# A change to a kernel

A Trainium2 kernel in raw Bass. Each change is traced through the code before it is run; then its result is given, and at the end why.

## The inputs

From the reference program:

~~~python
kernel_name = 'mk_gnn_ffn_d1_gnn_r8_e10ea5'
~~~

The reference program's inputs, by name, type and shape:

~~~text
x: float32 [3750, 256]
src: int32 [120000]
dst: int32 [120000]
edge_type_8: int32 [120000]
L0_gnn_conv_weights: float32 [8, 4, 256, 64]
L0_gnn_attn_l: float32 [8, 4, 64]
L0_gnn_attn_r: float32 [8, 4, 64]
L0_gnn_h_bias: float32 [256]
L0_ffn_Wr: float32 [256, 8]
L0_ffn_br: float32 [8]
L0_ffn_ln_g: float32 [8, 256]
L0_ffn_ln_b: float32 [8, 256]
L0_ffn_W1: float32 [8, 256, 1024]
L0_ffn_b1: float32 [8, 1024]
L0_ffn_W2: float32 [8, 1024, 256]
L0_ffn_b2: float32 [8, 256]
~~~

## The kernel

This version passes the check below. Parts that the changes do not touch are left out, as marked.

~~~python
from contextlib import ExitStack
import numpy as np
import concourse.bass as bass
import concourse.mybir as mybir
F32 = mybir.dt.float32
I32 = mybir.dt.int32
U32 = mybir.dt.uint32
ALU = mybir.AluOpType
ACT = mybir.ActivationFunctionType
AX = mybir.AxisListType
P = 128
N_NODES = 3750
N_EDGES = 120000
D = 256
HEADS = 4
HD = D // HEADS
RELS = 8
EXPERTS = 8
HID = 1024
TILES = -(-N_NODES // P)
ROWS = TILES * P
KD = D // P
KH = HID // P
FW = D + HEADS
UNIT = 128
BLK = 2
EBLOCKS = -(-N_EDGES // (BLK * UNIT))
CHUNK_ROWS = (EBLOCKS + 1) * BLK
PAIRS = EBLOCKS + TILES - 1
GB = 16
GU = GB * BLK
assert GU * HEADS == P
SIZES = [8] + [GB] * ((PAIRS - 18) // GB) + [10]
SHORT = GB - SIZES[0]
GROUPS = len(SIZES)
BASES = [sum(SIZES[:g]) for g in range(GROUPS)]
assert sum(SIZES) == PAIRS and all(n % 2 == 0 and 0 < n <= GB for n in SIZES)
QUAD = 4
BIG = 1.0e38
EPS = 1e-5
SLOPE = 0.2
GBUFS = 3
AHEAD = 3
LBP = 67
LBJ = EBLOCKS // LBP
assert LBP * LBJ == EBLOCKS
SLOT_TILE = 256
UNITS = (2 * N_NODES + EXPERTS * (P - 1)) // P
N_BIG = (-(-2 * N_NODES // P) - EXPERTS + 1) // 2
N_SMALL = UNITS - 2 * N_BIG
HALVES_OF = [2, 2, 1] * (N_BIG // 2) + [1] * (N_SMALL - N_BIG // 2)
STEPS_E = len(HALVES_OF)
assert (-(-2 * N_NODES // P) - EXPERTS) % 2 == 1 and N_BIG % 2 == 0 and sum(HALVES_OF) == UNITS and HALVES_OF.count(2) == N_BIG
REGION = ROWS + P
REGION_U = REGION // P
PAD_ROW = EXPERTS * REGION
NO_ROW = PAD_ROW + P
SLOTS = NO_ROW + 2 * P
IN_LAST = N_NODES - (TILES - 1) * P
W_BUFS = 3
DW = D + 2
E1_G = KD * HID
E1_B = E1_G + KD
E1_B1 = E1_B + KD
E1_W = E1_B1 + KH
C_ID, C_IOTA, C_MASKU, C_SELH, C_IOTA8, C_MASKB, C_THR, C_NUMBER, C_TILE, C_SELHT, C_TRI, C_HEAD, C_SLOT = (
    0, 128, 256, 288, 292, 300, 333, 362, 363, 392, 520, 648, 656)
C_NODE = C_SLOT + N_BIG
C_AWAY = C_NODE + 1
C_W = C_AWAY + 2
def constants():
# ... lines 72 to 76 left out
    c[:, C_SELH:C_SELH + HEADS] = p[:, None] % HEADS == np.arange(HEADS)[None, :]
    c[:, C_IOTA8:C_IOTA8 + RELS] = np.arange(RELS)[None, :]
    c[:, C_MASKB:C_MASKB + GB] = p[:, None] // (HEADS * BLK) == np.arange(GB)[None, :]
    c[:, C_NUMBER] = p
    c[:, C_THR:C_THR + TILES - 1] = P * (np.arange(TILES - 1)[None, :] + 1)
# ... lines 82 to 91 left out
def pair_numbers():
    n = np.full((GROUPS, GB), PAIRS, np.float32)
    for g in range(GROUPS):
        n[g, :SIZES[g]] = BASES[g] + np.arange(SIZES[g])
    return np.broadcast_to(n.reshape(1, GROUPS * GB), (TILES - 1, GROUPS * GB))
class Chain:
    def __init__(self, eng, sem):
        self.eng, self.sem, self.base, self.n = eng, sem, 0, 0
    def start(self, base):
        self.base, self.n = base, 0
    def __call__(self, ins):
        ins.then_inc(self.sem, 1)
        self.n += 1
        self.eng.wait_ge(self.sem, self.base + self.n)
def wait_apart(pool, sem, value, carrier):
    pool.wait_ge(sem, value)
    pool.sem_inc(carrier, 1)
def mean_var(dve, step, stats, mean, var):
    even, odd = stats[:, :, 1], stats[:, :, 4]
    dve.tensor_tensor(mean, even, odd, ALU.subtract)
    step(dve.tensor_tensor(var, stats[:, :, 2], stats[:, :, 5], ALU.add))
    step(dve.scalar_tensor_tensor(mean, mean, 0.25, mean, ALU.mult, ALU.mult))
    step(dve.scalar_tensor_tensor(var, var, 1.0 / D, mean, ALU.mult, ALU.add))
    step(dve.tensor_tensor(mean, even, odd, ALU.add))
    step(dve.tensor_scalar(mean, mean, 0.5, None, ALU.mult))
def load_records(sp, sb, edges, meta, g, landed, of=range(GB)):
    edge_rows = edges.rearrange("t h c e -> (t h) (c e)")
    for b in of:
        at = sp.value_load(sb["pair_row"][0:1, bass.ds(g, 1), b], min_val=0, max_val=(CHUNK_ROWS - BLK) * HEADS)
        sp.dma_start(meta[b * BLK * HEADS:(b + 1) * BLK * HEADS], edge_rows[bass.ds(at, BLK * HEADS), :]).then_inc(landed, 16)
def records_to_rows(dve, sb, meta, rows, g, ready, value):
    dst, src, typ = (meta[:, k * UNIT:(k + 1) * UNIT] for k in range(3))
    dve.scalar_tensor_tensor(rows[:, 0], src, float(RELS), typ, ALU.mult, ALU.add)
    dve.tensor_copy(rows[:, 2], typ)
    dve.tensor_scalar(rows[:, 1], dst, sb["tile_off"][:, bass.ds(g, 1)], None, ALU.add).then_inc(ready, 1)
    dve.wait_ge(ready, value)
def record_marks(dve, sb, rows, g, r):
    cat, reset = sb["cat"], sb["reset"]
    dve.tensor_scalar(cat[:, r, 2:4], rows[:, 1, 0:UNIT:UNIT - 1], 64.0, sb["tile_of"][:, bass.ds(g, 1)], ALU.mult, ALU.add)
    dve.tensor_copy(cat[:, r, 4:5], rows[:, 1, 0:1])
    dve.memset(reset[:, r, 0:UNIT + 1:UNIT], 0.0)
    return dve.tensor_tensor(reset[:, r, 1:UNIT], rows[:, 1, 1:UNIT], rows[:, 1, 0:UNIT - 1], ALU.not_equal)
def scale_marks(dve, sb, r):
    return dve.tensor_scalar(sb["reset"][:, r, 1:UNIT], sb["reset"][:, r, 1:UNIT], -BIG, None, ALU.mult)
def type_column(dve, sb, ps, r):
    iota8 = sb["cst"][:, C_IOTA8:C_IOTA8 + RELS]
    return dve.tensor_tensor(sb["typeT"][:, r], ps[:, 2 * P:3 * P:HEADS].unsqueeze(2).to_broadcast([P, GU, RELS]),
                             iota8.unsqueeze(1).to_broadcast([P, GU, RELS]), ALU.is_equal)
def index_columns(dve, sb, ps, r):
    dve.tensor_copy(sb["idxT"][:, r], ps[:, 0:P:HEADS])
    return dve.tensor_scalar(sb["ndlT"][:, r], ps[:, P:2 * P:HEADS], -1.0, None, ALU.mult)
def node_stage(nc, sb, x, conv, conv_t, attn, attn_rows, edges, numbers_dram, feats, slots_x, cst_dram, bias, xb_dram):
    with ExitStack() as ctx:
        def t(name, shape, dt=F32):
            return ctx.enter_context(nc.sbuf_tensor(name, shape, dt))
        def sem(name):
            return ctx.enter_context(nc.semaphore(name))
        W = D + 2 * HEADS
        BUFS = 3
        LEAD = 3
        BATCHES = ((0, LEAD + 1), (LEAD + 1, 14), (14, TILES))
        JOBS = [(i, pair) for pair in range(4) for i in range(LEAD)] + [(i, pair) for i in range(LEAD, TILES) for pair in range(4)]
        LAST_JOB = [max(n for n, job in enumerate(JOBS) if job[0] == i) for i in range(TILES)]
        xs = t("x_rows", [P, TILES, D])
        xb = t("x_biased", [P, TILES, D])
        bias_all = t("bias_all", [P, D])
        wext = t("wext", [P, KD, RELS, W])
        wt = t("wt", [P, KD, 2, D])
        attn_c = t("attn_c", [P, KD, RELS * 2])
        attn_d = t("attn_d", [P, KD, 4, HEADS])
        attn_all = t("attn_all", [P, 3, 2, 2, D])
# ... lines 163 to 170 left out
        pad_row = t("pad_row", [P, DW])
        frow = t("frow", [P, LEAD, RELS, FW])
        steps = TILES - 1
        last_i = t("last_i", [LBP, LBJ, 1], I32)
# ... lines 175 to 178 left out
        stair = t("stair", [steps, 1])
        numbers = t("numbers", [steps, GROUPS * GB])
        passed = t("passed", [steps, GROUPS * GB])
        at_pair = t("at_pair", [P, GROUPS, GB])
        row = t("row", [1, GROUPS * GB])
        meta = t("meta_n", [P, 2, 3 * UNIT], I32)
        rows = t("rows_n", [P, 3, UNIT])
        psF = ctx.enter_context(nc.psum_tensor("psF", [P, BUFS, 2, 512], F32))
        psT = ctx.enter_context(nc.psum_tensor("psT", [P, 512], F32))
        psW = ctx.enter_context(nc.psum_tensor("psW", [P, 512], F32))
        assert GROUPS * GB <= 512
        cst_in, attn_in, last_in = sem("cst_in"), sem("attn_in"), sem("last_in")
        wt_in, w_in = sem("wt_in"), [sem(f"w_in{pair}") for pair in range(4)]
# ... lines 192 to 208 left out
        ident = cst[:, C_ID:C_ID + P]
        feats_tiles = feats.rearrange("(n r) w -> n (r w)", r=RELS)
        x_tiles = x.rearrange("(t p) f -> p t f", p=P)
        last_of = edges[0:EBLOCKS * BLK].rearrange("(p j k) h c e -> p j k h c e", j=LBJ, k=BLK)[:, :, BLK - 1, 0, 0, UNIT - 1:UNIT]
        PLAN0 = 8
        COLUMNS = [PLAN0 + 7 + 4 * g for g in range(AHEAD)]
        def on_act(n):
            return n < 16 or n % 2 == 0
        def act_done(n):
            return sum(on_act(m) for m in range(n + 1))
        def dve_done(n):
            return n + 1 - act_done(n)
        def evacuate(eng, copy, mine, done, jobs):
            for n in jobs:
                if not mine(n):
                    continue
                i, pair = JOBS[n]
                q = i % LEAD
                if i >= LEAD:
                    eng.wait_ge(row_stored[q], 16 * (i // LEAD))
                eng.wait_ge(pair_ready, n + 1)
                copy(frow[:, q, 2 * pair:2 * pair + 2], psF[:, n % BUFS, :, 0:FW])
                copy(er_sb[:, i].rearrange("p (h r) -> p r h", r=RELS)[:, 2 * pair:2 * pair + 2],
                     psF[:, n % BUFS, :, FW:W]).then_inc(done, 1)
        with nc.Block() as block:
            @block.sync
            def _(sp):
# ... lines 236 to 239 left out
                for pair in range(4):
                    of = slice(2 * pair, 2 * pair + 2)
                    if pair == 0:
                        for k in range(KD):
                            sp.dma_start(wt[:, k], conv_t[k * P:(k + 1) * P, :].rearrange("p (r c) -> p r c", r=2)).then_inc(wt_in, 16)
                    else:
                        sp.dma_start(attn_all[:, pair - 1].rearrange("p r s c -> p (r s c)"),
                                     attn_rows[pair - 1:pair, :].to_broadcast([P, 4 * D])).then_inc(rows_in[pair - 1], 16)
                    for k in range(KD):
                        sp.dma_start(wext[:, k, of, 0:D], conv[k * P:(k + 1) * P, :].rearrange("p (r c) -> p r c", r=RELS)[:, of]).then_inc(
                            w_in[pair], 16)
                for b, (lo, hi) in enumerate(BATCHES[1:], 1):
# ... lines 252 to 256 left out
                for i in range(TILES):
                    if i == TILES - 1:
                        early = LAST_JOB[i] - 1
                        sp.wait_ge(copied_act, act_done(early))
                        sp.wait_ge(copied_dve, dve_done(early))
                        sp.dma_start(feats_tiles[i * P:(i + 1) * P, 0:(RELS - 2) * FW],
                                     frow[:, i % LEAD, 0:RELS - 2].rearrange("p r w -> p (r w)")).then_inc(part_stored, 16)
                    sp.wait_ge(copied_act, act_done(LAST_JOB[i]))
                    if dve_done(LAST_JOB[i]):
# ... lines 266 to 290 left out
            def _(pool):
                pool.memset(acc[:], 0.0).then_inc(acc_zero, 1)
                pool.wait_ge(bias_in, 16)
                for b, (lo, hi) in enumerate(BATCHES):
                    pool.wait_ge(x_in[b], 16)
                    pool.wait_ge(std_ready, b + 1)
                    for i in range(lo, hi):
                        ins = pool.tensor_tensor(xb[:, i], xs[:, i], bias_all[:], ALU.add)
                    ins.then_inc(xb_ready, 1)
            @block.vector
            def _(dve):
                step = Chain(dve, v_step)
                def norms(b):
                    lo, hi = BATCHES[b]
                    dve.wait_ge(x_in[b], 16)
                    for i in range(lo, hi):
                        ins = dve.bn_stats(stats[:, i], xs[:, i])
                    step(ins)
                    mean_var(dve, step, stats[:, lo:hi], mean[:, lo:hi], std[:, lo:hi])
                    dve.sem_inc(var_ready, 1)
                def scales(b):
                    lo, hi = BATCHES[b]
                    dve.wait_ge(std_ready, b + 1)
                    step(dve.reciprocal(rstd[:, lo:hi], std[:, lo:hi]))
                def normalise(i):
                    if i >= 2:
                        dve.wait_ge(xT_ready, i - 1)
                    dve.tensor_scalar(xh[:, i % 2], xs[:, i], mean[:, i:i + 1], rstd[:, i:i + 1],
                                      ALU.subtract, ALU.mult).then_inc(xh_ready, 1)
                def count_blocks():
                    dve.wait_ge(last_in, 32)
                    step(dve.tensor_copy(last_f[:], last_i[:].rearrange("p j o -> p (j o)")))
                    step(dve.tensor_tensor(below[:], last_f[:].unsqueeze(2).to_broadcast([LBP, LBJ, steps]),
                                           cst[0:LBP, C_THR:C_THR + steps].unsqueeze(1).to_broadcast([LBP, LBJ, steps]),
                                           ALU.is_lt))
                    dve.tensor_reduce(belows[:], below[:].rearrange("p j d -> p d j"), AX.X, ALU.add).then_inc(counts_ready, 1)
                def pass_pairs():
                    dve.wait_ge(counted, 1)
                    step(dve.tensor_tensor(stair[:], psW[0:steps, 0:1], cst[0:steps, C_NUMBER:C_NUMBER + 1], ALU.add))
                    dve.tensor_scalar(passed[:], numbers[:], stair[:], None, ALU.is_gt).then_inc(passed_ready, 1)
                def place_pairs():
                    dve.wait_ge(placed, 1)
                    flat = sb["pair_tile"][:].rearrange("p g b -> p (g b)")
                    dve.tensor_copy(flat, psW[0:1, 0:GROUPS * GB])
                    step(dve.tensor_tensor(row[:], numbers[0:1], psW[0:1, 0:GROUPS * GB], ALU.subtract))
                    dve.tensor_scalar(sb["pair_row"][:].rearrange("p g b -> p (g b)"), row[:], float(BLK * HEADS), None,
                                      ALU.mult).then_inc(pairs_ready, 1)
                    step(dve.tensor_tensor(at_pair[:], psW[:, 0:GROUPS * GB].rearrange("p (g b) -> p g b", b=GB),
                                           cst[:, C_MASKB:C_MASKB + GB].unsqueeze(1).to_broadcast([P, GROUPS, GB]), ALU.mult))
                    step(dve.tensor_reduce(sb["tile_of"][:], at_pair[:], AX.X, ALU.add))
                    step(dve.tensor_scalar(sb["tile_off"][:], sb["tile_of"][:], -float(P), None, ALU.mult))
                def rows_of(g):
                    dve.wait_ge(meta_in[g], 16 * GB)
                    if g:
                        dve.wait_ge(rowsT_ready, g)
                    records_to_rows(dve, sb, meta[:, g % 2], rows, g, rows_ready, g + 1)
                    step(record_marks(dve, sb, rows, g, g))
                    scale_marks(dve, sb, g)
                def columns_of(g):
                    dve.wait_ge(rowsT_ready, g + 1)
                    type_column(dve, sb, psW, g)
                    index_columns(dve, sb, psW, g)
                def first_logit_columns():
                    dve.wait_ge(fold_ready, 1)
                    for k in range(KD):
                        ins = dve.tensor_copy(wext[:, k, 0:2, D:W], psW[:, k * 16:k * 16 + 16].rearrange("p (r c) -> p r c", r=2))
                    ins.then_inc(w_ready, 1)
# ... lines 358 to 395 left out
                for i in range(LEAD, TILES):
# ... lines 397 to 399 left out
                    if i + 2 < TILES:
                        normalise(i + 2)
                    evacuate(dve, dve.tensor_copy, lambda n: not on_act(n), copied_dve, range(4 * i, 4 * i + 4))
                    if i == PLAN0 - 3:
                        count_blocks()
# ... lines 405 to 414 left out
                def deviation(b):
                    lo, hi = BATCHES[b]
                    act.wait_ge(var_ready, b + 1)
                    act.activation(std[:, lo:hi], std[:, lo:hi], ACT.Sqrt, bias=eps[:]).then_inc(std_ready, 1)
                def turned(i):
                    act.wait_ge(xT_ready, i + 1)
                    act.copy(xT[:, i % LEAD].rearrange("p k c -> p (k c)"), psT[:, 0:D]).then_inc(xT_copied, 1)
# ... lines 422 to 438 left out
            def _(pe):
                def turn(i):
                    pe.wait_ge(xh_ready, i + 1)
                    if i >= 1:
                        pe.wait_ge(xT_copied, i)
                    for k in range(KD):
                        ins = pe.transpose(psT[:, k * P:(k + 1) * P], xh[:, i % 2, k * P:(k + 1) * P], ident)
                    ins.then_inc(xT_ready, 1)
                def fold():
                    pe.wait_ge(wt_in, 16 * KD)
                    for k in range(KD):
                        for r in range(2):
                            at = k * 16 + r * 2 * HEADS
                            for c in range(KD):
                                ins = pe.matmul(psW[:, at:at + 2 * HEADS], wt[:, c, r, k * P:(k + 1) * P],
                                                attn_d[:, c, 2 * r:2 * r + 2].rearrange("p a h -> p (a h)"),
                                                start=c == 0, stop=c == KD - 1)
                    ins.then_inc(fold_ready, 1)
                def features(n):
                    i, pair = JOBS[n]
                    if n >= BUFS:
                        if on_act(n - BUFS):
                            pe.wait_ge(copied_act, act_done(n - BUFS))
                        else:
                            pe.wait_ge(copied_dve, dve_done(n - BUFS))
                    for j in range(2):
                        for k in range(KD):
                            ins = pe.matmul(psF[:, n % BUFS, j, 0:W], xT[:, i % LEAD, k], wext[:, k, 2 * pair + j],
                                            start=k == 0, stop=k == KD - 1)
                    ins.then_inc(pair_ready, 1)
# ... lines 469 to 484 left out
                for i in range(LEAD, TILES):
# ... lines 486 to 499 left out
                    if i == PLAN0:
                        pe.wait_ge(passed_ready, 1)
                        pe.matmul(psW[:, 0:GROUPS * GB], ones[0:steps, :], passed[:], start=True, stop=True).then_inc(placed, 1)
def edge_stage(nc, sb, edges, feats):
    with ExitStack() as ctx:
        def t(name, shape, dt=F32):
            return ctx.enter_context(nc.sbuf_tensor(name, shape, dt))
        def psum(name, shape):
            return ctx.enter_context(nc.psum_tensor(name, shape, F32))
        def sem(name):
            return ctx.enter_context(nc.semaphore(name))
# ... lines 511 to 517 left out
        rows = t("rows", [P, 3, UNIT])
        reset, cat, idxT, ndlT, typeT = sb["reset"], sb["cat"], sb["idxT"], sb["ndlT"], sb["typeT"]
        gath = t("gath", [P, GBUFS, GU, FW])
        hot = t("hot", [P, GBUFS, GU, P])
        hotT = t("hotT", [P, 2, QUAD * P])
        er_all = t("er_all", [P, GU * RELS * HEADS // 2])
        er_e = t("er_e", [P, GU, HEADS])
        e_sb = t("e_sb", [P, 2, P])
        seg = t("seg", [P, 2, UNIT])
# ... lines 527 to 536 left out
        BANKS = 4
        psOT = psum("psOT", [P, 512])
        psE = psum("psE", [P, 512])
        psS = psum("psS", [P, 512])
        psA = psum("psA", [P, 512])
        psP = psum("psP", [P, BANKS, 512])
        S_ET, S_LV, S_YZ, S_PHI, S_DT = 0, 128, 288, 352, 356
        SLOTS_Q = GU // QUAD
        LAG = 3
        PQ = QUAD // BLK
# ... lines 547 to 556 left out
        def quads(g):
            if not isinstance(g, int):
                return SLOTS_Q
            return SIZES[g] // PQ if 0 <= g < GROUPS else 0
        def pairs_before(g):
            return BASES[g] if isinstance(g, int) else g * GB - SHORT
        def quads_before(g):
            return BASES[g] // PQ if isinstance(g, int) else g * SLOTS_Q - SHORT // PQ
        def bank(g, b, r):
            return ((BASES[g] if isinstance(g, int) else GB * r - SHORT) + b) % BANKS
        def landed(g, r, n):
            if isinstance(g, int):
                return 16 * BLK * sum(SIZES[r:g + 1:GBUFS])
            return 16 * BLK * GB * (n + 1) - (16 * BLK * SHORT if r == 0 else 0)
        def freed(g, j):
            if isinstance(g, int):
                return BASES[g - GBUFS] + min(PQ * j + PQ, SIZES[g - GBUFS])
            return pairs_before(g - GBUFS) + PQ * j + PQ
        def each_period(eng, body, first, last_loop):
            for g in range(first):
                body(g, g % GBUFS, g // GBUFS)
            loops = (last_loop + 1 - first) // GBUFS
            with eng.Fori(0, loops) as i:
                for k in range(first, first + GBUFS):
                    body(i * GBUFS + k, k % GBUFS, i + k // GBUFS)
            for g in range(first + GBUFS * loops, GROUPS + 1):
                body(g, g % GBUFS, g // GBUFS)
        def there(g):
            return not isinstance(g, int) or 0 <= g < GROUPS
        LAST_LOOP = GROUPS - 4
        with nc.Block() as block:
            @block.sync
            def _(sp):
                load_records(sp, sb, edges, meta, AHEAD, meta_in)
                def period(g, r, n):
                    if there(g + AHEAD + 1):
                        sp.wait_ge(rows_ready, g + 1)
                        load_records(sp, sb, edges, meta, g + AHEAD + 1, meta_in)
                each_period(sp, period, 2, GROUPS - AHEAD - 2)
            @block.gpsimd
            def _(pool):
                def gather_features(g, r, n):
                    if not there(g):
                        return
                    if not isinstance(g, int) or g >= AHEAD:
                        wait_apart(pool, idx_ready, g - (AHEAD - 1), carrier)
                    for j in range(quads(g)):
                        if not isinstance(g, int) or g >= GBUFS:
                            wait_apart(pool, sum_ready, freed(g, j), carrier)
                        for u in range(j * QUAD, (j + 1) * QUAD):
                            pool.indirect_dma_start(gath[:, r, u], None, feats,
                                                    bass.IndirectOffsetOnAxis(ap=idxT[:, r, u:u + 1], axis=0)).then_inc(gath_in[r], 16)
                each_period(pool, gather_features, GBUFS + 1, GROUPS - 2)
            @block.vector
            def _(dve):
                step = Chain(dve, v_step)
                def meta_rows(g, r):
                    dve.wait_ge(meta_in, 16 * GB * (g - (AHEAD - 1)))
                    records_to_rows(dve, sb, meta, rows, g, rows_ready, g - (AHEAD - 1))
                    step(record_marks(dve, sb, rows, g, r))
                    scale_marks(dve, sb, r)
                def meta_columns(g, r):
                    dve.wait_ge(rowsT_ready, g - (AHEAD - 1))
                    step(type_column(dve, sb, psS, r))
                    index_columns(dve, sb, psS, r).then_inc(idx_ready, 1)
                def pick_right(g, r, b):
                    half = GU // 2
                    us = slice(b * half, (b + 1) * half)
                    dve.wait_ge(er_done, quads_before(g) + min(quads(g), (b + 1) * SLOTS_Q // 2))
                    all4 = er_all[:].rearrange("p (u h r) -> p u h r", u=half, r=RELS)
                    step(dve.tensor_tensor(all4, psE[:].rearrange("p (u h r) -> p u h r", r=RELS, h=HEADS),
                                           typeT[:, r, us].unsqueeze(2).to_broadcast([P, half, HEADS, RELS]), ALU.mult))
                    dve.tensor_reduce(er_e[:, us], all4, AX.X, ALU.add).then_inc(picked, 1)
                    if b == 0:
                        dve.wait_ge(picked, g * 2 + 1)
                def logits(g, r, n):
                    dve.wait_ge(picked, g * 2 + 2)
                    dve.wait_ge(gath_in[r], landed(g, r, n))
                    e0 = e_sb[:, 0].rearrange("p (u h) -> p u h", h=HEADS)
                    step(dve.tensor_tensor(e0, gath[:, r, :, D:FW], er_e[:], ALU.add))
                    dve.scalar_tensor_tensor(e_sb[:, 1], e_sb[:, 0], SLOPE, e_sb[:, 0], ALU.mult, ALU.max).then_inc(e_ready, 1)
                def chunk_maxima(g, r):
                    fwd, bwd = reset[:, r, 0:UNIT], reset[:, r, UNIT:0:-1]
                    dve.wait_ge(eT_ready, g + 1)
                    step(dve.tensor_tensor_scan(seg[:, 0], fwd, psS[:, S_ET:S_ET + UNIT], -BIG, ALU.add, ALU.max))
                    step(dve.tensor_tensor_scan(seg[:, 1, ::-1], bwd, seg[:, 0, ::-1], -BIG, ALU.add, ALU.max))
                    step(dve.tensor_copy(cat[:, r, 0:2], seg[:, 1, 0:UNIT:UNIT - 1]))
                    dve.tensor_tensor(spread[:], cat[:, r].unsqueeze(2).to_broadcast([P, 5, GU]),
                                      masku.unsqueeze(1).to_broadcast([P, 5, GU]), ALU.mult).then_inc(spread_ready, 1)
                def chain_maxima(g):
                    lf, ll, kf, kl, fp = (psS[0:HEADS, S_LV + k * GU:S_LV + (k + 1) * GU] for k in range(5))
                    k_last, r_last = lv[:, 0], lv[:, 1]
                    go_on, no_go, single, both, m_first, tail = (lv[:, k] for k in range(2, 8))
                    used = SIZES[g] * BLK if isinstance(g, int) else GU
                    dve.wait_ge(lv_ready, g + 1)
                    step(dve.tensor_copy(k_last[:, 1:GU + 1], kl))
                    dve.tensor_scalar(first_hot[:], iota[0:HEADS, :], fp[:, 0:1], None, ALU.is_equal)
                    step(dve.tensor_tensor(go_on[:, 0:GU], kf, k_last[:, 0:GU], ALU.is_equal))
                    dve.tensor_tensor(single[:, 0:GU], kf, k_last[:, 1:GU + 1], ALU.is_equal)
                    step(dve.tensor_scalar(no_go[:, 0:GU], go_on[:, 0:GU], 1.0, BIG, ALU.subtract, ALU.mult))
                    step(dve.tensor_scalar(single[:, 0:GU], single[:, 0:GU], 1.0, BIG, ALU.subtract, ALU.mult))
                    step(dve.tensor_tensor(both[:, 0:GU], no_go[:, 0:GU], single[:, 0:GU], ALU.min))
                    step(dve.tensor_tensor_scan(r_last[:, 1:GU + 1], both[:, 0:GU], ll, r_last[:, 0:1], ALU.add, ALU.max))
                    step(dve.tensor_tensor(m_first[:, 0:GU], r_last[:, 0:GU], no_go[:, 0:GU], ALU.add))
                    step(dve.tensor_tensor(m_first[:, 0:GU], m_first[:, 0:GU], lf, ALU.max))
                    dve.tensor_copy(tail[:, GU - 1:GU], r_last[:, GU:GU + 1])
                    step(dve.tensor_tensor(tail[:, 0:GU - 1], m_first[:, 1:GU], no_go[:, 1:GU], ALU.add))
                    step(dve.tensor_tensor(tail[:, 0:GU - 1], tail[:, 0:GU - 1], r_last[:, 1:GU], ALU.max))
# ... lines 665 to 669 left out
                    dve.tensor_scalar(phi_diag[:], ident[0:HEADS, 0:HEADS], phi_log[:], None, ALU.mult).then_inc(yz_ready, 1)
                    dve.tensor_copy(k_last[:, 0:1], k_last[:, used:used + 1])
                    step(dve.tensor_copy(r_last[:, 0:1], r_last[:, used:used + 1]))
                def shifts(g, r):
                    fwd, bwd = reset[:, r, 0:UNIT], reset[:, r, UNIT:0:-1]
                    dve.wait_ge(yzT_ready, g + 1)
                    step(dve.tensor_tensor(yz_all[:], psS[:, S_YZ:S_YZ + 2 * GU].rearrange("p (y u) -> p y u", y=2),
                                           masku.unsqueeze(1).to_broadcast([P, 2, GU]), ALU.mult))
                    step(dve.tensor_reduce(yz_col[:], yz_all[:], AX.X, ALU.add))
                    step(dve.tensor_tensor_scan(seg[:, 0], fwd, seg[:, 1], yz_col[:, 0:1], ALU.add, ALU.max))
                    step(dve.tensor_tensor_scan(seg[:, 1, ::-1], bwd, seg[:, 0, ::-1], yz_col[:, 1:2], ALU.add, ALU.max))
                    dve.tensor_tensor(dn[:], psS[:, S_ET:S_ET + UNIT], seg[:, 1], ALU.subtract).then_inc(dn_ready, 1)
                def load_tiles(g, j):
                    if j >= quads(g):
                        return None
                    at = []
                    for b in range(PQ * j, PQ * j + PQ):
                        d = dve.value_load(pair_tile[0:1, bass.ds(g, 1), b], min_val=0, max_val=TILES - 1)
                        at.append(acc[:, bass.ds(d, 1), :].rearrange("p a w -> p (a w)"))
                    return at
                def scale(g, r, j):
                    if j >= quads(g):
                        return
                    feat = gath[:, r, j * QUAD:(j + 1) * QUAD, 0:D].rearrange("p u (h d) -> p u h d", h=HEADS)
                    alpha = psA[:, r * P + j * QUAD * HEADS:r * P + (j + 1) * QUAD * HEADS].rearrange("p (u h) -> p u h", h=HEADS)
                    dve.tensor_tensor(feat, feat, alpha.unsqueeze(3).to_broadcast([P, QUAD, HEADS, HD]),
                                      ALU.mult).then_inc(scaled, 1)
                def add(g, j, r, into):
                    if j >= quads(g):
                        return
                    for b in range(PQ * j, PQ * j + PQ):
                        dve.wait_ge(sum_ready, pairs_before(g) + b + 1)
                        dve.tensor_tensor(into[b % PQ], into[b % PQ], psP[:, bank(g, b, r), 0:FW], ALU.add).then_inc(sum_used, 1)
                        dve.wait_ge(sum_used, pairs_before(g) + b + 1)
                def carry_over(g, into):
                    dve.tensor_tensor(into[:, D:FW], into[:, D:FW], phi[:], ALU.mult)
                    feat = into[:, 0:D].rearrange("p (h d) -> p h d", h=HEADS)
                    step(dve.tensor_tensor(feat, feat, phi[:].unsqueeze(2).to_broadcast([P, HEADS, HD]), ALU.mult))
                dve.memset(lv[:, 0, 0:1], -1.0)
                step(dve.memset(lv[:, 1, 0:1], -BIG))
                step(dve.memset(lv[:, 5, GU:GU + 1], 0.0))
                used = SIZES[0] * BLK
                assert used == GU // 2
                dve.memset(gath[:, 0, used:, D:FW], 0.0)
                dve.memset(er_e[:, used:], 0.0)
                pick_right(0, 0, 0)
                dve.sem_inc(picked, 1)
                logits(0, 0, 0)
                STEPS = 29
                prologue = []
                def period(g, r, n):
                    if not there(g):
                        return
                    if not isinstance(g, int) or 1 <= g <= LAST_LOOP + 1:
                        if not prologue:
                            prologue.append(step.base + step.n)
                        step.start(prologue[0] + (g - 1) * STEPS)
                    a, ra, rn = g - 1, (r - 1) % GBUFS, (r + 1) % GBUFS
                    sums2, sums3 = load_tiles(a, 2), load_tiles(a, 3)
                    add(a, 2, ra, sums2)
                    scale(a, ra, 4)
                    chunk_maxima(g, r)
                    add(a, 3, ra, sums3)
                    scale(a, ra, 5)
                    sums4 = load_tiles(a, 4)
                    chain_maxima(g)
                    if there(g + 1):
                        pick_right(g + 1, rn, 0)
                    add(a, 4, ra, sums4)
                    scale(a, ra, 6)
                    scale(a, ra, 7)
                    sums5, sums6 = load_tiles(a, 5), load_tiles(a, 6)
                    shifts(g, r)
                    add(a, 5, ra, sums5)
                    add(a, 6, ra, sums6)
                    dve.wait_ge(exp_ready, g + 1)
                    scale(g, r, 0)
                    sums7, sums0 = load_tiles(a, 7), load_tiles(g, 0)
                    if there(g + AHEAD):
                        meta_rows(g + AHEAD, r)
                    add(a, 7, ra, sums7)
                    carry_over(g, sums0[0])
                    scale(g, r, 1)
# ... lines 753 to 761 left out
                    if there(g + 1):
                        logits(g + 1, rn, n if r < GBUFS - 1 else n + 1)
                    assert isinstance(g, int) or step.n == STEPS, step.n
                each_period(dve, period, 2, LAST_LOOP)
                last, r = GROUPS - 1, (GROUPS - 1) % GBUFS
# ... lines 767 to 770 left out
            def _(act):
                def one_hot(g, r, j):
                    if j >= quads(g):
                        return
                    if j == 0 and (not isinstance(g, int) or g >= AHEAD):
                        act.wait_ge(idx_ready, g - (AHEAD - 1))
                    if not isinstance(g, int) or g >= GBUFS:
                        act.wait_ge(sum_ready, freed(g, j))
                    for k in range(QUAD):
# ... lines 780 to 785 left out
                def copy(g, j):
                    if j >= quads(g):
                        return
                    act.wait_ge(hotT_ready, quads_before(g) + j + 1)
                    act.copy(hotT[:, j % 2], psOT[:]).then_inc(hotT_copied, 1)
# ... lines 791 to 799 left out
                def period(g, r, n):
                    if not there(g):
                        return
                    for s in range(SLOTS_Q):
# ... lines 804 to 809 left out
                        if s + 3 < SLOTS_Q:
                            one_hot(g + 1, (r + 1) % GBUFS, s + 3)
                        else:
                            one_hot(g + 2, (r + 2) % GBUFS, s + 3 - SLOTS_Q)
                        if s + 2 < SLOTS_Q:
                            copy(g + 1, s + 2)
                        else:
                            copy(g + 2, s + 2 - SLOTS_Q)
                each_period(act, period, 3, LAST_LOOP)
            @block.tensor
            def _(pe):
                def meta_rows(g):
                    pe.wait_ge(rows_ready, g - (AHEAD - 1))
                    for k in range(3):
                        ins = pe.transpose(psS[:, k * P:(k + 1) * P], rows[:, k], ident)
                    ins.then_inc(rowsT_ready, 1)
                def turn(g, r, j):
                    if j >= quads(g):
                        return
                    pe.wait_ge(hot_ready, quads_before(g) + j + 1)
                    if j or not isinstance(g, int) or g > 0:
                        pe.wait_ge(hotT_copied, quads_before(g) + j)
                    for k in range(QUAD):
                        ins = pe.transpose(psOT[:, k * P:(k + 1) * P], hot[:, r, j * QUAD + k], ident)
                    ins.then_inc(hotT_ready, 1)
                def right_logits(g, j):
                    if not 0 <= j < quads(g):
                        return
                    W = RELS * HEADS
# ... lines 839 to 845 left out
                    for k in range(QUAD):
                        u = j * QUAD + k
                        ins = pe.matmul(psE[:, u * W % 512:u * W % 512 + W], hotT[:, j % 2, k * P:(k + 1) * P],
                                        tables[k // BLK], start=True, stop=True)
                    ins.then_inc(er_done, 1)
                def total(g, r, j):
                    if j >= quads(g):
                        return
                    pe.wait_ge(scaled, quads_before(g) + j + 1)
                    for b in range(PQ * j, PQ * j + PQ):
                        if not isinstance(g, int) or pairs_before(g) + b >= BANKS:
                            pe.wait_ge(sum_used, pairs_before(g) + (b - BANKS + 1))
                        for u in range(b * BLK, (b + 1) * BLK):
                            ins = pe.matmul(psP[:, bank(g, b, r), 0:FW], hot[:, r, u], gath[:, r, u],
                                            start=u % BLK == 0, stop=u % BLK == BLK - 1)
                        ins.then_inc(sum_ready, 1)
                for j in range(SLOTS_Q):
# ... lines 863 to 869 left out
                def period(g, r, n):
                    if not there(g):
                        return
                    def slot(s):
                        if s + 2 < SLOTS_Q:
                            turn(g + 1, (r + 1) % GBUFS, s + 2)
                        else:
                            turn(g + 2, (r + 2) % GBUFS, s + 2 - SLOTS_Q)
                        if s + 1 < SLOTS_Q:
# ... lines 879 to 881 left out
                        if s < SLOTS_Q - LAG:
                            total(g - 1, (r - 1) % GBUFS, s + LAG)
                        else:
                            total(g, r, s - (SLOTS_Q - LAG))
                    pe.wait_ge(e_ready, g + 1)
# ... lines 887 to 908 left out
def route_stage(nc, sb, xb, wr, br, slots_x, experts1, experts2, b2, out):
    with ExitStack() as ctx:
        def t(name, shape, dt=F32):
            return ctx.enter_context(nc.sbuf_tensor(name, shape, dt))
        def sem(name):
            return ctx.enter_context(nc.semaphore(name))
        BT = 6
        NB = TILES // BT
        assert BT * NB == TILES
        E = EXPERTS
        cst, acc = sb["cst"], sb["acc"]
# ... lines 920 to 947 left out
        whole = t("whole", [1, E], I32)
        units = t("units", [1, E])
        pairs = t("pairs", [1, E])
        ends = t("ends", [1, 2, E])
# ... lines 952 to 958 left out
        psT = ctx.enter_context(nc.psum_tensor("psT_r", [P, 2, 512], F32))
        psL = ctx.enter_context(nc.psum_tensor("psL", [P, 512], F32))
        psC = ctx.enter_context(nc.psum_tensor("psC_r", [P, 512], F32))
# ... lines 962 to 971 left out
        C_END = E * BT
        def batch(b):
            return slice(b * BT, b * BT + BT)
# ... lines 975 to 998 left out
                def deviation(b):
                    act.wait_ge(var_ready, b + 1)
                    act.activation(std[:], std[:], ACT.Sqrt).then_inc(std_ready, 1)
                def normalise(b, i, k, to):
                    return act.activation(to, xs[:, b * BT + i], ACT.Identity, bias=off[:, b % 2, k, i:i + 1],
                                          scale=scl[:, b % 2, k, i:i + 1])
                def turned(n):
                    act.wait_ge(xtT_ready, n + 1)
                    act.copy(xtT[:, n % 2].rearrange("p k c -> p (k c)"), psT[:, n % 2, 0:D]).then_inc(xtT_copied, 1)
# ... lines 1008 to 1056 left out
                def mean_of_edges(b):
                    part = acc[:, batch(b), 0:D].rearrange("p t (h d) -> p t h d", h=HEADS)
                    return dve.tensor_tensor(part, part, rden[:, batch(b)].unsqueeze(3).to_broadcast([P, BT, HEADS, HD]), ALU.mult)
                def moments(b):
                    dve.wait_ge(x_in[b], 16)
                    step(dve.tensor_tensor(xs[:, batch(b)], xs[:, batch(b)], acc[:, batch(b), 0:D], ALU.add))
                    dve.sem_inc(xs_ready, 1)
                    for i in range(BT):
                        ins = dve.bn_stats(stats[:, i], xs[:, b * BT + i])
                    step(ins)
                    mean_var(dve, step, stats[:], mean[:], std[:, 0])
                    step(dve.tensor_scalar(std[:, 1], std[:, 0], 1.0 + EPS, EPS * EPS, ALU.mult, ALU.add))
                    step(dve.tensor_scalar(std[:, 0], std[:, 0], EPS, None, ALU.add))
                    dve.sem_inc(var_ready, 1)
                def factors(b):
                    dve.wait_ge(std_ready, b + 1)
                    step(dve.reciprocal(scl[:, b % 2], std[:]))
                    dve.scalar_tensor_tensor(off[:, b % 2], mean[:].unsqueeze(1).to_broadcast([P, 2, BT]), -1.0, scl[:, b % 2],
                                             ALU.mult, ALU.mult).then_inc(norm_ready, 1)
                    dve.wait_ge(norm_ready, b + 1)
# ... lines 1077 to 1171 left out
            def _(pool):
                for n in range(TILES):
                    wait_apart(pool, xn_ready, n + 1, carrier)
                    if n % BT == 0:
                        wait_apart(pool, slots_ready, n // BT + 1, carrier)
                    for k in range(2):
                        pool.indirect_dma_start(slots_x, bass.IndirectOffsetOnAxis(ap=slot_i[:, k, n:n + 1], axis=0),
                                                xn[:, n, k], None).then_inc(scattered, 16)
                pool.wait_ge(scattered, 32 * TILES)
def step_index(n):
    at = HALVES_OF[:n].count(HALVES_OF[n])
    return at if HALVES_OF[n] == 2 else N_BIG + at
def load_weights(sp, sb, n, experts1, experts2, b2):
    at = step_index(n)
    e = sp.value_load(sb["expert_of"][0:1, at:at + 1], min_val=0, max_val=EXPERTS - 1)
    sp.dma_start(sb["w1buf"][:, n], experts1[bass.ds(e * P, P), :]).then_inc(sb["w1_in"][n], 16)
    sp.dma_start(sb["w2buf"][:, n], experts2[bass.ds(e * P, P), :]).then_inc(sb["w2_in"][n], 16)
    sp.dma_start(sb["b2_all"][:, n], b2[bass.ds(e, 1), :].to_broadcast([P, D])).then_inc(sb["w2_in"][n], 16)
def expert_stage(nc, sb, experts1, experts2, b2, slots_x, out):
    with ExitStack() as ctx:
        def t(name, shape, dt=F32):
            return ctx.enter_context(nc.sbuf_tensor(name, shape, dt))
        def sem(name):
            return ctx.enter_context(nc.semaphore(name))
        HALVES = SLOT_TILE // P
        BANKS = 4
        N = STEPS_E
        CYCLE = 6
        RING = CYCLE
# ... lines 1201 to 1208 left out
        psX = ctx.enter_context(nc.psum_tensor("psX", [P, 2, 512], F32))
        psH = ctx.enter_context(nc.psum_tensor("psH", [P, BANKS, 512], F32))
        psY = ctx.enter_context(nc.psum_tensor("psY", [P, 2, 512], F32))
# ... lines 1212 to 1218 left out
        def running(amount):
            return [sum(amount(n) for n in range(m)) for m in range(N + 1)]
        def per_bank(n):
            return 512 // (HALVES_OF[n] * P)
# ... lines 1223 to 1229 left out
            def __init__(self, i, k):
                self.i, self.k = i, k
                self.number = k if i is None else i * CYCLE + k
                self.q, self.w, self.z = k % 2, k % W_BUFS, k % RING
                self.halves = HALVES_OF[k] if k < N else 0
                self.slots = self.halves * P
            def after(self, d):
                return Step(self.i, self.k + d)
            def there(self):
                return self.i is not None or self.k < N
            def count(self, table):
                return table[self.k] if self.i is None else self.i * table[CYCLE] + table[self.k]
            def times(self):
                return self.k // W_BUFS if self.i is None else self.i * (CYCLE // W_BUFS) + self.k // W_BUFS
            def bank(self, g):
                return (groups_before[self.k] + g) % BANKS
            def bank_free(self, g):
                at = groups_before[self.k] + g - BANKS
                if self.i is None:
                    return sum(group_sizes[:at + 1]) if at >= 0 else None
                cycle = groups_before[CYCLE]
                done = sum(group_sizes[:at + 1]) if at >= 0 else sum(group_sizes[:at + 1 + cycle]) - KH * CYCLE
                return self.i * (KH * CYCLE) + done
            def at_table(self):
                if self.halves == 2:
                    return self.count(bigs_before)
                return self.count(smalls_before) + N_BIG
        def each_step(eng, body):
            loops = (N - W_BUFS) // CYCLE - 1
            for k in range(CYCLE):
                body(Step(None, k))
            with eng.Fori(1, loops + 1) as i:
                for k in range(CYCLE):
                    body(Step(i, k))
            for k in range(CYCLE * (loops + 1), N):
                body(Step(None, k))
        def w1(w, k, m):
            return w1buf[:, w, k * HID + m * P:k * HID + (m + 1) * P]
        def w2(w, m):
            return w2buf[:, w, m * D:(m + 1) * D]
        with nc.Block() as block:
            @block.sync
            def _(sp):
                def load_rows(st):
                    at = sp.value_load(sb["row_of"][0:1, bass.ds(st.at_table(), 1)], min_val=0, max_val=SLOTS - st.slots)
                    sp.dma_start(xrow[:, st.q, 0:st.halves], slots_x[bass.ds(at, st.slots), :].rearrange(
                        "(j p) f -> p j f", p=P)).then_inc(x_in[st.q], 16)
# ... lines 1277 to 1298 left out
            def _(pool):
                def body(st):
                    if st.i is not None or st.k > 0:
                        pool.wait_ge(y_added[1 - st.q], st.count(added_before[1 - st.q]) * 16)
                    for j in range(st.halves):
                        wait_apart(pool, y_scaled, st.count(halves_before) + j + 1, carrier)
                        pool.indirect_dma_start(out, bass.IndirectOffsetOnAxis(ap=node[:, st.z, j], axis=0), yrow[:, st.q, j], None,
                                                compute_op=ALU.add).then_inc(y_added[st.q], 16)
                each_step(pool, body)
                for q in range(2):
                    pool.wait_ge(y_added[q], added_before[q][N] * 16)
            @block.tensor
            def _(pe):
                def turn(st):
                    n = st.number
                    pe.wait_ge(x_in[st.q], (n - st.q) * 8 + 16)
                    if st.i is not None or st.k >= 2:
                        pe.wait_ge(xe_ready, n - 1)
                    for k in range(KD):
                        for j in range(st.halves):
                            ins = pe.transpose(psX[:, st.q, k * st.slots + j * P:k * st.slots + (j + 1) * P],
                                               xrow[:, st.q, j, k * P:(k + 1) * P], ident)
                    ins.then_inc(xT_ready, 1)
# ... lines 1322 to 1334 left out
                def second_layer(st):
                    pe.wait_ge(w2_in[st.w], st.times() * 32 + 32)
                    pe.wait_ge(h_used, st.number * KH + KH)
                    before = st.count(halves_before)
                    for j in range(st.halves):
                        if st.i is not None or before + j >= 2:
                            pe.wait_ge(y_copied, before + (j - 1))
                        for m in range(KH):
                            ins = pe.matmul(psY[:, (halves_before[st.k] + j) % 2, 0:D], hT[:, st.q, m, j * P:(j + 1) * P], w2(st.w, m),
                                            start=m == 0, stop=m == KH - 1)
                        ins.then_inc(y_ready, 1)
# ... lines 1346 to 1348 left out
                def body(st):
                    if st.after(1).there():
                        first_layer(st.after(1))
                    if st.after(2).there():
                        turn(st.after(2))
                    second_layer(st)
                each_step(pe, body)
            @block.scalar
            def _(act):
                def body(st):
                    together = per_bank(st.k)
                    if st.i is not None or st.k >= 2:
                        act.wait_ge(y_copied, st.count(halves_before) - HALVES_OF[(st.k - 1) % CYCLE if st.i is not None else st.k - 1])
                    for m in range(KH):
                        g, at = divmod(m, together)
                        if at == 0:
                            act.wait_ge(h_ready, st.count(groups_before) + g + 1)
                        act.activation(hT[:, st.q, m, 0:st.slots], psH[:, st.bank(g), at * st.slots:(at + 1) * st.slots],
                                       ACT.Gelu, bias=w1buf[:, st.w, E1_B1 + m:E1_B1 + m + 1]).then_inc(h_used, 1)
                each_step(act, body)
            @block.vector
            def _(dve):
                def keep_tail(st):
                    dve.wait_ge(x_in[st.q], (st.number - st.q) * 8 + 16)
                    dve.tensor_copy(node[:, st.z, 0:st.halves], xrow[:, st.q, 0:st.halves, D:D + 1])
                    dve.tensor_copy(gate[:, st.z, 0:st.halves], xrow[:, st.q, 0:st.halves, D + 1]).then_inc(tail_kept, 1)
                def affine(st):
                    dve.wait_ge(xT_ready, st.number + 1)
                    dve.wait_ge(w1_in[st.w], st.times() * 16 + 16)
                    if st.i is not None or st.k >= 2:
                        last = KH // per_bank((st.k - 1) % CYCLE if st.i is not None else st.k - 1)
                        dve.wait_ge(h_ready, st.count(groups_before) - last)
                    for k in range(KD):
                        ins = dve.tensor_scalar(xeT[:, st.q, k, 0:st.slots], psX[:, st.q, k * st.slots:(k + 1) * st.slots],
                                                w1buf[:, st.w, E1_G + k:E1_G + k + 1], w1buf[:, st.w, E1_B + k:E1_B + k + 1],
                                                ALU.mult, ALU.add)
                    ins.then_inc(xe_ready, 1)
# ... lines 1386 to 1405 left out
def build(nc, ins, out):
    feats = nc.dram_tensor("feats", (ROWS * RELS, FW), F32, kind="Internal").ap()
    slots_x = nc.dram_tensor("slots_x", (SLOTS, DW), F32, kind="Internal").ap()
    xb = nc.dram_tensor("xb", (ROWS, D), F32, kind="Internal").ap()
    with ExitStack() as ctx:
        def keep(name, shape, dt=F32):
            return ctx.enter_context(nc.sbuf_tensor(name, shape, dt))
# ... lines 1413 to 1434 left out
        sb["w1_in"] = [ctx.enter_context(nc.semaphore(f"w1_in{q}")) for q in range(W_BUFS)]
        sb["w2_in"] = [ctx.enter_context(nc.semaphore(f"w2_in{q}")) for q in range(W_BUFS)]
        route_stage(nc, sb, xb, ins["wr"], ins["br"], slots_x, ins["experts1"], ins["experts2"], ins["b2"], out)
        expert_stage(nc, sb, ins["experts1"], ins["experts2"], ins["b2"], slots_x, out)
def kernel(x, src, dst, edge_type_8, L0_gnn_conv_weights, L0_gnn_attn_l, L0_gnn_attn_r, L0_gnn_h_bias, L0_ffn_Wr,
# ... lines 1440 to 1442 left out
    def padded(a, rows, fill=0):
        a = np.asarray(a)
        return np.concatenate([a, np.full((rows - a.shape[0],) + a.shape[1:], fill, a.dtype)])
    def chunks(a, fill):
        return padded(a, CHUNK_ROWS * UNIT, fill).reshape(CHUNK_ROWS, UNIT)
    def columns(a, chunk):
        return np.asarray(a).reshape(EXPERTS, chunk, P).transpose(0, 2, 1)
# ... lines 1450 to 1472 left out
    ins = {name: nc.dram_tensor(f"in_{name}", a.shape, mybir.dt.from_np(a.dtype), kind="ExternalInput").ap()
           for name, a in arrays.items()}
    out = nc.dram_tensor("out", (ROWS + P, D), F32, kind="ExternalOutput").ap()
# ... lines 1476 to 1479 left out
~~~

## The check

Each version is built for the chip and then run in the instruction-level simulator with its race detector on. The run must end, and the outputs must be finite and agree with the reference within bounds. A version can fail by a data race, a semaphore race, a deadlock, NaN or inf, wrong values, a read of memory that it has not written, or a refusal by the build. The simulator fills memory that was never written with NaN and refuses most reads of bytes that still belong to an earlier tile.

## Change 1, to the kernel above

~~~diff
--- before.py
+++ after.py
@@ -30,7 +30,7 @@
 GB = 16
 GU = GB * BLK
 assert GU * HEADS == P
-SIZES = [8] + [GB] * ((PAIRS - 18) // GB) + [10]
+SIZES = [4] + [GB] * ((PAIRS - 18) // GB) + [14]
 SHORT = GB - SIZES[0]
 GROUPS = len(SIZES)
 BASES = [sum(SIZES[:g]) for g in range(GROUPS)]
@@ -621,11 +621,12 @@
                     index_columns(dve, sb, psS, r).then_inc(idx_ready, 1)
                 def pick_right(g, r, b):
                     half = GU // 2
-                    us = slice(b * half, (b + 1) * half)
+                    units = half if not isinstance(g, int) or g else SIZES[0] * BLK
+                    us = slice(b * half, b * half + units)
                     dve.wait_ge(er_done, quads_before(g) + min(quads(g), (b + 1) * SLOTS_Q // 2))
-                    all4 = er_all[:].rearrange("p (u h r) -> p u h r", u=half, r=RELS)
-                    step(dve.tensor_tensor(all4, psE[:].rearrange("p (u h r) -> p u h r", r=RELS, h=HEADS),
-                                           typeT[:, r, us].unsqueeze(2).to_broadcast([P, half, HEADS, RELS]), ALU.mult))
+                    all4 = er_all[:, 0:units * RELS * HEADS].rearrange("p (u h r) -> p u h r", u=units, r=RELS)
+                    step(dve.tensor_tensor(all4, psE[:, 0:units * RELS * HEADS].rearrange("p (u h r) -> p u h r", r=RELS, h=HEADS),
+                                           typeT[:, r, us].unsqueeze(2).to_broadcast([P, units, HEADS, RELS]), ALU.mult))
                     dve.tensor_reduce(er_e[:, us], all4, AX.X, ALU.add).then_inc(picked, 1)
                     if b == 0:
                         dve.wait_ge(picked, g * 2 + 1)
@@ -709,7 +710,7 @@
                 step(dve.memset(lv[:, 1, 0:1], -BIG))
                 step(dve.memset(lv[:, 5, GU:GU + 1], 0.0))
                 used = SIZES[0] * BLK
-                assert used == GU // 2
+                assert used <= GU // 2
                 dve.memset(gath[:, 0, used:, D:FW], 0.0)
                 dve.memset(er_e[:, used:], 0.0)
                 pick_right(0, 0, 0)
~~~

### Trace

1. The diff by hunk.
 - `SIZES` goes from 8, 30 times 16, 10 to 4, 30 times 16, 14. It feeds `SHORT`, `BASES`, quad counts, `psP` banks, and the thresholds on `gath_in`, `sum_ready`, `sum_used`, `er_done`, `scaled`.
 - `pick_right` takes `units` columns for group 0 and cuts `er_all`, `psE`, `typeT` and `er_e` to that length.
 - The prologue assertion becomes `used <= GU // 2`; `used` bounds the memsets of `gath[:, 0]` and `er_e`.

2. Sizes. `EBLOCKS` is ceil(120000/256) = 469, `TILES` is 30 and `PAIRS` is 498. The middle repeats (498-18)/16 = 30 times, so 4+480+14 = 498. All sizes are even and at most 16, and `GROUPS` stays 32, so both assertions on `SIZES` hold. `SHORT` is 12; `BASES` is 0, 4, 20, ..., 484.

3. Do the loop forms agree with the integer forms? `pairs_before(g)` = 16g-12 gives 4 at g=1 and 484 at g=31, equal to `BASES`. `quads_before(g)` = 8g-6 gives 2 and 242, equal to `BASES[g]//2`. In `bank`, (16r-12+b)%4 is b%4, and `BASES[g]`%4 is 0. For `landed` on slot 0, 32*(4+16n) = 512(n+1)-384, and 16*2*12 = 384. The forms agree on the first, middle and last groups.

4. `hotT[:, j % 2]` alternates by quad within a group. Group 0 now has 2 quads, an even number, so group 1's quad 0 takes buffer 0 after buffer 1. The 7 quads of group 31 are odd, yet no group follows. `turn(1,...)` waits `hotT_copied` at 2+j, which is the number of copies before it.

5. `pick_right(0, 0, 0)`: `units` is 4*2 = 8 because `g` is the integer 0. The wait is `er_done` >= 0 + min(2, 4) = 2, and `right_logits` increments once per quad, guarded by `j < quads(g)`. Two quads write units 0..7, `psE` columns 0..255. The read is `psE[:, 0:256]`, so it stops where the writes stop; the former read of 512 columns would have met unwritten columns.
 Shapes: `er_all[:, 0:256]` becomes [P,8,4,8]; the `psE` view is [P,8,4,8]; `typeT[:, 0, 0:8]` unsqueezed at 2 broadcasts to [P,8,4,8]; the reduction gives [P,8,4] into `er_e[:, 0:8]`. `er_all` holds 512 elements. There is one PSUM tensor input, legal for VectorE in the Trainium skill's PSUM page.
 For other integer groups and loop expressions, `units` is 16 and the code is as before.

6. Does `logits(0, 0, 0)` see unwritten bytes? It reads `gath[:, 0, :, D:FW]` and `er_e` over all 32 units. `used` is 8, so the memsets cover units 8..31 in both. Units 0..7 of `gath` come from 2*4 = 8 indirect DMAs at 16 each, 128; `landed(0,0,0)` is 16*2*4 = 128. Units 0..7 of `er_e` come from step 5. The sets meet with neither gap nor overlap, so DMA and memset never touch one byte together. On order, the memsets precede `pick_right`, whose chained `step` and `picked` waits sit on later VectorE instructions. The page on ScalarE/VectorE queues in PSUM calls them strict FIFO.

7. `picked` counts: the reduction makes 1, the wait inside is `0*2+1`, then `dve.sem_inc(picked, 1)` makes 2, and `logits` waits 2. The number of increments is unchanged, so group 1 starts at 2.

8. Reuse of slot 0 by group 3. `freed(3, j)` is 0 + min(2j+2, 4): 2, 4, 4, ... Group 0 increments `sum_ready` once per pair, four times, so 4 is reachable. Could the gather into units 8..31 hit the memset bytes before `logits(0)` has read them? Sum 1 needs `scaled`, scaling follows `exp_ready`, and that depends on `e_ready` raised by `logits`' last instruction. The chain orders memset and read before the gather. Pool takes both thresholds through `wait_apart`.

9. PSUM accumulators: group 0 has pairs 0..3 in banks 0..3, all below `BANKS`, without waits. Group 1's first pair, 4, waits `sum_used` >= 1, and bank 0 is the one pair 0 used. At pair 484 in group 31 the wait is 481, bank 0, last held by pair 480. Each bank is released by the right add.

10. VectorE trip for g=1: `add(0, 2..7)` and `scale(0, 4..7)` return since `quads(0)` is 2, and `load_tiles` returns None, unused by the skipped adds. PE `total(0, 3..7)` returns likewise. `scaled` thresholds for group 1 begin at 3, after two scalings of group 0. Chained steps do not lie in `add` or `scale`, so the loop count of 29 is independent of the sizes. The lines 753-761 with the remaining quads of a period are not printed; quads 0 and 1 exist in every group.

11. `chain_maxima(0)`: `used` is 8. `k_last[:, 8]` holds `kl` of unit 7 because `k_last[:, 1:GU+1]` is copied from `kl`, and `r_last[:, 8]` is the running maximum through unit 7. They become column 0 for group 1, the correct carry. Padding units 8..31 use pair number `PAIRS`: tile 29, chunk row (498-29)*8 = 3752, the maximum `load_records` permits, (940-2)*4. `meta` is loaded for all 16 pairs in any case, so their marks are written; their real-node sums are never taken because `total` stops at quad 2.

12. Last group: 28 units. `pick_right(31, ..., 1)` waits `er_done` >= 242+7 = 249, all that are produced. It reads columns 384..511 of `psE`, last written by quad 3 of the same group, so finite. `gath` units 28..31 hold group 28's rows, written earlier. These feed only padding.
 The tail of VectorE (767-770), the PE tail (887-908) and the ScalarE and PE prologues are not printed. Whether they name a fixed number of quads, 5 then and 7 now, cannot be read; the printed helpers all guard with `quads(g)`. That is an opening left for a hang.

13. Weighing. The thresholds, banks and carried columns follow `SIZES` on every printed line. The riskiest new access is the `psE` read for group 0, closed by `us = slice(b * half, b * half + units)` with the matching `0:units * RELS * HEADS` slices; the memsets from `used` close the rest. Left-out tails carry a small residual risk of deadlock. The forecast is that the version will pass.

Verdict before the run: it passes the check (chance of passing: 88 in 100).

### Result

The version passed the check. It also gave the right result on a Trainium2 chip.

## Why change 1 passed

A near version read memory that it had not written, or went out of bounds:

~~~text
RuntimeError: Attempt to read data for psum tensor psE (id: 5) accessed memory that's potentially conflicting with
  - psF (line 186, 
~~~

From that version to this one:

~~~diff
--- before.py
+++ after.py
@@ -622,9 +622,10 @@
                 def pick_right(g, r, b):
                     half = GU // 2
-                    us = slice(b * half, (b + 1) * half)
+                    units = half if not isinstance(g, int) or g else SIZES[0] * BLK
+                    us = slice(b * half, b * half + units)
                     dve.wait_ge(er_done, quads_before(g) + min(quads(g), (b + 1) * SLOTS_Q // 2))
-                    all4 = er_all[:].rearrange("p (u h r) -> p u h r", u=half, r=RELS)
-                    step(dve.tensor_tensor(all4, psE[:].rearrange("p (u h r) -> p u h r", r=RELS, h=HEADS),
-                                           typeT[:, r, us].unsqueeze(2).to_broadcast([P, half, HEADS, RELS]), ALU.mult))
+                    all4 = er_all[:, 0:units * RELS * HEADS].rearrange("p (u h r) -> p u h r", u=units, r=RELS)
+                    step(dve.tensor_tensor(all4, psE[:, 0:units * RELS * HEADS].rearrange("p (u h r) -> p u h r", r=RELS, h=HEADS),
+                                           typeT[:, r, us].unsqueeze(2).to_broadcast([P, units, HEADS, RELS]), ALU.mult))
                     dve.tensor_reduce(er_e[:, us], all4, AX.X, ALU.add).then_inc(picked, 1)
                     if b == 0:
@@ -712,6 +713,6 @@
                 assert used <= GU // 2
                 dve.memset(gath[:, 0, used:, D:FW], 0.0)
+                dve.memset(er_e[:, used:], 0.0)
                 pick_right(0, 0, 0)
-                step(dve.memset(er_e[:, used:], 0.0))
                 dve.sem_inc(picked, 1)
                 logits(0, 0, 0)
~~~

Group 0 now has 4 pairs, so 4 * `BLK` = 8 units and 2 quads. `right_logits` writes 8 units of 32 columns each, `psE` columns 0 to 255. The easiest place to break was `pick_right(0, 0, 0)`, which used to read all 512 columns. What keeps it right is `units = half if not isinstance(g, int) or g else SIZES[0] * BLK`, with `psE[:, 0:units * RELS * HEADS]` cut to match.

The near version had the smaller group but still read `psE[:]`. Columns 256 to 511 had no write yet in the edge stage, and the simulator refused the read of `psE` as conflicting with `psF`, the node stage's PSUM tensor; likely some of those bytes still counted as `psF`'s. The rule comes from the checker, as the message shows.

The kernel before the change could read the whole bank because `SIZES[0]` was 8: 16 units fill 512 columns, and `assert used == GU // 2` pinned that.

With the shorter slice, `er_e[:, 0:8]` is written by the reduction and `er_e[:, used:]` by the memset, so `logits` finds all 32 units written.

The trace in hindsight. The forecast was right. Step 5 decided it: 2 quads, 8 units, 256 columns written and 256 read; it also foresaw that the 512-column read would meet unwritten columns, which the near version's message bears out. Step 6 closes the other half: units 8 to 31 from the memsets, and 8 * 16 = 128 on `gath_in`.

The last sentence of step 3 is too wide: for group 31 the loop form of `landed` would give 512 * 11 = 5632 and the integer form gives 32 * 174 = 5568, and for group 0 the loop form of `pairs_before` would give -12. Nothing turns on it, because the printed loops evaluate `landed` and `pairs_before` for neither group. The other steps hold.

Steps 10 and 12 left the unprinted rest of the period and the tails open; the pass settles that they cope with 2 quads in the first group and 7 in the last in the simulator, and the chip result agrees.

To carry over. When a first group is made smaller, recount the PSUM columns its matmuls write and check that the first read of that bank takes no more. Check too that a memset covers every unit left out of the shortened result.
